# A change to a kernel

A Trainium2 kernel in raw Bass. Each change is traced through the code before it is run; then its result is given, and at the end why.

## The inputs

From the reference program:

~~~python
kernel_name = 'mk_macaron_d1_jaxref_r4_59a0f5'
~~~

The reference program's inputs, by name, type and shape:

~~~text
L0_attn_x: float32 [8, 1024, 256]
L0_attn_W: float32 [256, 256]
L0_attn_k_norm_w: float32 [16]
L0_attn_o_norm_w: float32 [256]
L0_attn_o_norm_b: float32 [256]
L0_attn_eta_raw: float32 [16]
L0_attn_lam_logit: float32 [16]
L0_ffn_wf: float32 [256, 256]
L0_ffn_uf: float32 [256, 256]
L0_ffn_bf: float32 [256]
L0_ffn_wi: float32 [256, 256]
L0_ffn_ui: float32 [256, 256]
L0_ffn_bi: float32 [256]
L0_ffn_wc: float32 [256, 256]
L0_ffn_uc: float32 [256, 256]
L0_ffn_bc: float32 [256]
L0_ffn_wo: float32 [256, 256]
L0_ffn_uo: float32 [256, 256]
L0_ffn_bo: float32 [256]
L0_ffn_in_c: float32 [256]
~~~

## The kernel

This version passes the check below. Parts that the changes do not touch are left out, as marked.

~~~python
from contextlib import ExitStack
import concourse.bass as bass
from concourse import mybir
F32 = mybir.dt.float32
I32 = mybir.dt.int32
ALU = mybir.AluOpType
ACT = mybir.ActivationFunctionType
AX = mybir.AxisListType
P = 128
B, L, D, H = 8, 1024, 256, 16
HD = D // H
KT = D // P
NB = L // P
C = 16
# ... lines 15 to 21 left out
WF, WI, WC, WO, WS, UF, UI, UC, UO = range(9)
class Link:
    def __init__(self, eng, sem, base):
        self.eng, self.sem, self.at = eng, sem, base
# ... lines 26 to 35 left out
def rsqrt(eng, link, y, x, a, src, eps, scale, ops):
    for k in ops:
        if k == 0:
            ins = eng.tensor_scalar(x, src, scale, eps, ALU.mult, ALU.add)
        elif k == 1:
            ins = eng.tensor_scalar(y.bitcast(I32), x.bitcast(I32), -0.5, MAGIC, ALU.mult, ALU.add)
        elif k % 3 == 2:
            ins = eng.tensor_tensor(a, y, y, ALU.mult)
        elif k % 3 == 0:
# ... lines 45 to 50 left out
class LayerNorm:
# ... lines 52 to 71 left out
    def apply(self, act, n, dst, src, tiles):
        act.wait_ge(self.found, (n + 1) * LN_OPS)
        for b in tiles:
            act.activation(dst[:, b, :], src[:, b, :], ACT.Identity, bias=self.nm[:, b:b + 1],
                           scale=self.rs[:, b:b + 1]).then_inc(self.applied, 1)
class Block:
    def __init__(self, n):
        self.n, self.p = n, n % 2
        self.real = 0 <= n < NB
        self.reuses = n >= 2
        self.landed = 16 * (n // 2 + 1)
        self.quarters_landed = 4 * self.landed
    def ahead(self, d):
        return Block(self.n + d)
def wait_pos(eng, sem, value):
    if value > 0:
        eng.wait_ge(sem, value)
# ... lines 89 to 103 stand in the diff
TILE = 8
SOLO = 6
JOIN = TILE * SOLO
FIRST_HOP = JOIN + 1
SECOND = TILE * NB
AT_POST = TILE
END = SECOND + TILE * NB + 3
# ... lines 111 to 116 stand in the diff
    table, counts, turn, behind_hop, ahead_of_hop = {}, [0] * 8, {}, {}, {}
    last_hop = None
    def put(bank, *key):
        table[key] = (bank, counts[bank])
        counts[bank] += 1
        if bank >= 4:
            behind_hop[key] = last_hop
    def singles(banks, *keys):
        for key in keys:
            k = turn.get(banks, 0)
            put(banks[k % len(banks)], *key)
            turn[banks] = k + 1
    def pairs(banks, *keys):
        for key in keys:
            for par in range(2):
                put(banks[par], *key, par)
# ... lines 133 to 139 stand in the diff
        elif name == "al":
            singles((4, 5), ("al", n))
        elif name in ("v01", "v23"):
            singles((4, 5), *four("v", n, (0, 1) if name == "v01" else (2, 3)))
        elif name in GRAMS:
            pairs((6, 7), ("g", n, int(name[1])))
        elif name in UNITS:
            m = int(name[2])
            put(6 + m % 2, "ta", n, m)
    singles((4, 5), *four("fr1", 0))
    for b in range(SOLO):
# ... lines 151 to 167 stand in the diff
        n = b - NB
        if t == 0 and n < NB:
            singles((4, 5) if i == JOIN else (2,), *four(*(("fr1", b) if n < 0 else ("fr2", n)), (2, 3)))
# ... lines 171 to 183 stand in the diff
def build(nc, x, weights, cols, rows, lanes, out):
    ctx = ExitStack()
    with ctx:
        def sb(name, shape):
# ... lines 188 to 190 left out
        x1_d = nc.dram_tensor("x1_scratch", (NB, P, B, D), F32).ap()
        xs_d = nc.dram_tensor("xs_scratch", (CHUNKS, P, LS * 32), F32).ap()
        kg_d = nc.dram_tensor("kg_scratch", (NB, P, 2 * P * HD), F32).ap()
        e_d = nc.dram_tensor("e_scratch", (2, P, P * HD), F32).ap()
        alpha_d = nc.dram_tensor("alpha_scratch", (NB, P, P), F32).ap()
# ... lines 196 to 218 left out
        rms = sb("rms", [P, P])
        BD = B * D
# ... lines 221 to 252 left out
        bank = [Bank(k, ps[k], sem) for k in range(8)]
        FILL, BEHIND_HOP, AHEAD_OF_HOP = fill_table()
        z_done = sem("p2_z_done")
        def refill(pe, *key):
            k, o = FILL[key]
            wait_pos(pe, bank[k].read, o)
            if BEHIND_HOP.get(key) is not None:
                pe.wait_ge(z_done, SETS * min(BEHIND_HOP[key] + 1, HOPS - 1))
            return bank[k]
        def filled(eng, *key):
            k, o = FILL[key]
            eng.wait_ge(bank[k].full, o + 1)
            return bank[k]
        def emptied(eng, *key):
            k, o = FILL[key]
            eng.wait_ge(bank[k].read, o + 1)
# ... lines 269 to 271 left out
        GATES = [(w, u, j * D + m * P, m) for w, u, j in ((WF, UF, 0), (WI, UI, 1)) for m in range(KT)]
        CAND = [(WC, UC, m * P, m) for m in range(KT)]
        XMM = [(0, w, col, m, k) for w, _, col, m in GATES for k in range(KT)] + \
# ... lines 275 to 277 left out
        NX, FI = len(XMM), len(GATES) * KT
        class Ffn:
            def __init__(self, tag, fr, ct, hs, solo, stats, xnT):
# ... lines 281 to 286 left out
                self.h_full = sem(f"{tag}_h_full")
# ... lines 288 to 290 left out
            def g_b(self, b):
                return [ps[2], ps[3]] if b.n < self.solo else [ps[1]]
            def h_b(self, b):
# ... lines 294 to 296 left out
            def pe_front(self, pe, b, fills):
                for j in fills:
                    r, k = j // 2, j % 2
                    pe.wait_ge(self.ln.applied, 8 * b.n + 4 * r + 4)
                    dst = refill(pe, self.fr, b.n, j)
                    for e in range(4):
                        mm = pe.transpose(dst.ps[:, e * P:(e + 1) * P], xn[:, 4 * r + e, k * P:(k + 1) * P], ident)
                    mm.then_inc(dst.full, 1)
            def act_front(self, act, b, fills):
                for j in fills:
                    r, k = j // 2, j % 2
                    if j in (0, 2):
                        wait_pos(act, self.h_full, 4 * (b.n - len(self.xnT)) + 2 + j)
# ... lines 310 to 312 left out
            def act_apply(self, act, b, tiles):
                if b.n > 0:
                    filled(act, self.fr, b.n - 1, 3)
                self.ln.apply(act, b.n, xn, xt[b.p], tiles)
            def pe_step(self, pe, b, t, lo=0, hi=2 * NX):
                fi_b, g_b = self.fi_b(b), self.g_b(b)
                turns = len(fi_b)
                banks = (fi_b[t % turns], g_b[t % turns])
                full = (self.fi_full, self.g_full)
                for x in range(lo, hi):
                    if t == 0 and x >= NX:
                        break
                    g, w, col, m, k = (XMM + CMM)[x]
                    if x == 0:
                        if t in (0, 4):
                            emptied(pe, self.fr, b.n, t // 2)
                            emptied(pe, self.fr, b.n, t // 2 + 1)
                        if t < turns:
                            wait_pos(pe, self.h_read, 5 * (b.n - 1) + self.freed(b, t))
                        else:
                            pe.wait_ge(self.fi_read, 8 * b.n + t - turns + 1)
                    if x == FI and t > 0:
                        wait_pos(pe, self.g_read, 8 * b.n + t - turns + 1)
                    if x == NX:
                        pe.wait_ge(self.c_done, 8 * b.n + t)
                    rhs = self.xnT[b.n % len(self.xnT)][:, k, t, :] if x < NX else cst[:, k * P:(k + 1) * P]
                    mm = pe.matmul(banks[g][:, col:col + P], wt[:, w, k, m * P:(m + 1) * P], rhs,
                                   start=(x in (0, FI)), stop=(k == KT - 1 and (t == 0 or x >= NX)),
                                   skip_group_check=True)
                    last = x + (NX if t == 0 else 0)
                    if last in (NX + FI - 1, 2 * NX - 1):
                        mm.then_inc(full[g], 1)
            def act_step(self, act, b, t, parts=(0, 1)):
                q = t % 2
                fi_b, g_b = self.fi_b(b), self.g_b(b)
                fi, gb = fi_b[t % len(fi_b)], g_b[t % len(g_b)]
                bias = bias0 if t == 0 else colv
                if 0 in parts:
# ... lines 351 to 358 left out
                if 1 in parts:
# ... lines 360 to 364 left out
            def dve_step(self, dve, b, t, parts=(0, 1)):
                q = t % 2
                if 0 in parts:
# ... lines 368 to 376 left out
                if 1 in parts:
# ... lines 378 to 381 left out
            def pe_cterm(self, pe, b):
                pe.wait_ge(self.c_done, 8 * b.n + 8)
                dst = refill(pe, self.ct, b.n)
                for k in range(KT):
# ... lines 386 to 404 stand in the diff
                dve.tensor_tensor(cterm, src.ps[:, 0:D], rowv[:, 0, :], ALU.add).then_inc(src.read, 1)
            def dve_h(self, dve, b, j):
                dve.wait_ge(self.h_full, 4 * b.n + j + 1)
                emptied(dve, self.ct, b.n)
                wait_pos(dve, self.x_done, 4 * b.n + j + 1 - len(self.hs))
                dve.tensor_tensor(self.hs[j % len(self.hs)], self.h_b(b)[j].rearrange("p (e d) -> p e d", e=2),
                                  cterm.unsqueeze(1).to_broadcast([P, 2, D]), ALU.add).then_inc(self.h_read, 2 if j == 0 else 1)
            def act_h(self, act, b, j):
                act.wait_ge(self.h_read, 5 * b.n + j + 2)
                h = self.hs[j % len(self.hs)]
                act.activation(h, h, ACT.Tanh).then_inc(self.h_act, 1)
            def dve_x(self, dve, b, j):
                dve.wait_ge(self.h_act, 4 * b.n + j + 1)
                v = xt[b.p][:, 2 * j:2 * j + 2, :]
                dve.scalar_tensor_tensor(out=v, in0=self.hs[j % len(self.hs)], scalar=0.5, in1=v,
                                         op0=ALU.mult, op1=ALU.add).then_inc(self.x_done, 1)
        ff = Ffn("f1", "fr1", "ct1", hs, SOLO, stats_buf[0], [cols_of(io[:, BD:2 * BD])])
        x_out = by_turns("p1_x_out")
        kg_out, xs_stored, alpha_out = sem("p1_kg_out"), sem("p1_xs_stored"), sem("p1_alpha_out")
        ln2 = LayerNorm(stats_buf[1], "p1_ln2", sem)
        sq_done, ms_done, key_done, kg_done, halves, g_half, solved = (
            sem(f"p1_{k}") for k in ("sq_done", "ms_done", "key_done", "kg_done", "halves", "g_half", "solved"))
        KEY_OPS, KG_OPS = 2, 4
        MS_OPS = 1 + RSQRT_OPS
        SOLVE = 2 + 2 * (C - 2)
# ... lines 430 to 441 left out
        def gram_of(f, par):
            gh, pp = f // 2, f % 2
            v = gram.rearrange("p (g r e) i -> p g r e i", r=4, e=2)
            return v[:, 8 * gh:8 * gh + 8, 2 * pp + par, :, :]
        def fills_of(name):
            return (0, 1) if name.endswith("01") else (2, 3)
# ... lines 448 to 456 stand in the diff
                ff.ln.stats_bn(dve, n, xt[b.p], bn_buf[3])
            elif name == "lc1":
                ff.ln.coefficients_bn(dve, n, bn_buf[3])
            elif name == "sums":
                dve.wait_ge(sq_done, n + 1)
                wait_pos(dve, key_done, KEY_OPS * n)
                link(dve.tensor_reduce(rms, by_head(key_half), AX.X, ALU.add))
            elif name == "rms":
# ... lines 465 to 467 left out
                rsqrt(dve, link, rms, rms_x, rms_a, rms, RMS_EPS, 1.0 / HD, range(RSQRT_OPS))
            elif name == "key":
# ... lines 470 to 472 left out
                dve.tensor_tensor(by_head(key_rows), by_head(key_rows), rms.unsqueeze(2).to_broadcast([P, P, HD]), ALU.mult).then_inc(key_done, 1)
            elif name == "keys":
                dve.wait_ge(key_done, KEY_OPS * n + 1)
                if n >= 2:
                    filled(dve, "ta", n - 2, 6)
                    filled(dve, "ta", n - 2, 7)
                dve.tensor_tensor(kv_of(n).rearrange("p (b h) w -> p b h w", h=H)[:, :, :, 0:HD], key_rows.rearrange("p (b h d) -> p b h d", h=H, d=HD),
# ... lines 480 to 487 stand in the diff
                    filled(dve, "g", n, 1, 0)
                    filled(dve, "g", n, 1, 1)
                for e in range(2):
                    dve.tensor_scalar(keyTm[:, e, :, :], keyT[:, 8 * gh:8 * gh + 8, :], w_mask[:, e:e + 1], None, ALU.mult).then_inc(halves, 1)
            elif name in GRAMS:
                f = int(name[1])
                for par in range(2):
                    dve.wait_ge(g_half, 8 * n + 2 * f + par + 1)
                    src = filled(dve, "g", n, f, par)
                    dve.scalar_tensor_tensor(out=gram_of(f, par),
                                             in0=src.ps.rearrange("p (g e i) -> p g e i", e=2, i=2 * C)[:, :, :, C:2 * C],
                                             scalar=mask[:, 1:2], in1=gram_of(f, par),
                                             op0=ALU.mult, op1=ALU.add).then_inc(src.read, 1)
        def prep_pool(pool, n, name):
            if name == "keys":
                wait_pos(pool, kg_out, 64 * n)
                pool.wait_ge(key_done, KEY_OPS * n + 1)
                for r in range(KG_OPS):
                    pool.tensor_tensor(kg_rows.rearrange("p (b h w) -> p b h w", h=H, w=2 * HD)[:, 2 * r:2 * r + 2, :, 0:HD],
# ... lines 507 to 512 stand in the diff
                else:
                    pe.wait_ge(ln2.applied, 8 * n + 8)
                for j in pair_of(name):
                    r, k = j // 2, j % 2
                    dst = refill(pe, "lt", n, j)
                    for e in range(4):
                        mm = pe.transpose(dst.ps[:, e * P:(e + 1) * P], xn2[:, 4 * r + e, k * P:(k + 1) * P], ident)
                    mm.then_inc(dst.full, 1)
            elif name in ("v01", "v23"):
                for j in fills_of(name):
                    if j == 0:
                        emptied(pe, "lt", n, 2)
                        emptied(pe, "lt", n, 3)
                    dst = refill(pe, "v", n, j)
                    for e in range(2):
                        for k in range(KT):
                            mm = pe.matmul(dst.ps[:, e * D:(e + 1) * D], xn2T[:, k, 2 * j + e, :], wt[:, WS, k, :],
                                           start=(e == 0 and k == 0), stop=(k == KT - 1), skip_group_check=True)
                    mm.then_inc(dst.full, 1)
            elif name in ("kt0", "kt1"):
                if name == "kt0":
                    pe.wait_ge(key_done, KEY_OPS * n + 1)
                for j in pair_of(name):
                    dst = refill(pe, "kt", n, j)
                    for e in range(4):
# ... lines 538 to 550 stand in the diff
                        tok = slice(32 * q, 32 * q + 32)
# ... lines 552 to 561 stand in the diff
                ln2.apply(act, n, xn2, xt[b.p], range(8))
            elif name in ("ap0", "ap1"):
                ff.act_apply(act, b, range(4 * int(name[2]), 4 * int(name[2]) + 4))
            elif name in ("lt0", "lt1"):
# ... lines 566 to 569 left out
            elif name == "square":
                act.activation(key_half, key_rows, ACT.Square).then_inc(sq_done, 1)
            elif name in ("v01", "v23"):
                for j in fills_of(name):
                    src = filled(act, "v", n, j)
                    if j == 0 and n >= 2:
                        filled(act, "ta", n - 2, 6)
                        filled(act, "ta", n - 2, 7)
                    act.copy(kv_of(n)[:, 32 * j:32 * j + 32, HD:2 * HD], by_head(src.ps)).then_inc(src.read, 1)
            elif name in ("kt0", "kt1"):
                for j in pair_of(name):
                    src = filled(act, "kt", n, j)
                    act.copy(keyT[:, 4 * j:4 * j + 4, :], src.ps.rearrange("p (g t) -> p g t", t=P)).then_inc(src.read, 1)
            elif name in GRAMS:
# ... lines 584 to 587 left out
                for par in range(2):
                    src = filled(act, "g", n, f, par)
                    act.activation(gram_of(f, par), src.ps.rearrange("p (g e i) -> p g e i", e=2, i=2 * C)[:, :, :, 0:C],
                                   ACT.Copy, scale=mask[:, 0:1]).then_inc(g_half, 1)
        INV = {"inv1": range(C - 2, 10, -1), "inv2": range(10, 4, -1), "inv3": range(4, 0, -1)}
# ... lines 593 to 596 left out
        def xs_of(m):
            kh, par = m // 2 % 2, m % 2
            return xs_rows[:, par, 16 * kh:16 * kh + 16, :]
        def solve_dve(dve, n, name):
            base = n * SOLVE
            if name in ("gt0", "gt1"):
# ... lines 603 to 608 left out
            if name == "gt1":
                link = Link(dve, solved, base)
                emptied(dve, "gt", n, 2)
                emptied(dve, "gt", n, 3)
# ... lines 613 to 615 left out
            for m in INV.get(name, ()):
                link = Link(dve, solved, base + 2 + 2 * (C - 2 - m))
# ... lines 618 to 624 left out
            if name in ("tt0", "tt1"):
                if n > 0:
                    filled(dve, "ta", n - 1, 6)
                    filled(dve, "ta", n - 1, 7)
                for j in pair_of(name)[1:]:
                    src = filled(dve, "tt", n, j)
# ... lines 631 to 637 stand in the diff
                dve.tensor_scalar(xs_of(m), src.ps.rearrange("p (k t) -> p k t", t=32), w_x, None, ALU.mult).then_inc(src.read, 1)
        def solve_act(act, n, name):
            if name == "al":
                src = filled(act, "al", n)
                wait_pos(act, alpha_out, 16 * n)
                act.copy(alpha[:, 2, :], src.ps[:, 0:P]).then_inc(src.read, 1)
            if name in ("tt0", "tt1"):
                if n > 0:
                    filled(act, "ta", n - 1, 6)
                    filled(act, "ta", n - 1, 7)
                for j in pair_of(name)[:1]:
                    src = filled(act, "tt", n, j)
# ... lines 650 to 656 stand in the diff
                act.activation(xs_of(m), src.ps.rearrange("p (k t) -> p k t", t=32), ACT.Copy, scale=w_x).then_inc(src.read, 1)
        def solve_pe(pe, n, name):
            if name in ("gt0", "gt1"):
                emptied(pe, "g", n, 3, 0)
                emptied(pe, "g", n, 3, 1)
                v = gram.rearrange("p l i -> p i l")
                for j in pair_of(name):
                    dst = refill(pe, "gt", n, j)
                    for e in range(4):
                        mm = pe.transpose(dst.ps[:, e * P:(e + 1) * P], v[:, 4 * j + e, :], ident)
                    mm.then_inc(dst.full, 1)
            if name == "al":
                pe.wait_ge(solved, n * SOLVE + 1)
                dst = refill(pe, "al", n)
                pe.transpose(dst.ps[:, 0:P], alpha_l, ident).then_inc(dst.full, 1)
            if name in ("tt0", "tt1"):
                pe.wait_ge(solved, (n + 1) * SOLVE)
                v = inv.rearrange("p (t i) -> p i t", i=C)
                for j in pair_of(name):
                    dst = refill(pe, "tt", n, j)
# ... lines 677 to 700 stand in the diff
            for behind, name in names:
                if 0 <= b.n - behind < NB:
                    prep(eng, b.n - behind, name)
                    solve(eng, b.n - behind, name)
        def nothing(eng, n, name):
# ... lines 706 to 710 left out
        def load_x(sp, b, quarters):
            for j in quarters:
                sp.wait_ge(ln2.applied, 8 * (b.n - 2) + 2 * j + 2)
                sp.wait_ge(x_out[b.p], b.ahead(-2).quarters_landed)
                sp.dma_start(xt[b.p][:, 2 * j:2 * j + 2, :], x_v[b.n][:, 2 * j:2 * j + 2, :]).then_inc(x_in[b.p], 16)
        def store_kg(sp, b, quarters):
            for j in quarters:
                part = slice(j * 2 * BD // 4, (j + 1) * 2 * BD // 4)
                sp.wait_ge(kg_done, KG_OPS * b.n + j + 1)
                sp.dma_start(kg_d[b.n][:, part], kg_rows[:, part]).then_inc(kg_out, 16)
        def store_alpha(sp, b):
            emptied(sp, "al", b.n)
            sp.dma_start(alpha_d[b.n], alpha[:, 2, :]).then_inc(alpha_out, 16)
        def store_xs(sp, b, qp):
            for m in range(4 * qp, 4 * qp + 4):
                emptied(sp, "ta", b.n, m)
            for r in range(2):
                sp.dma_start(xs_d[Q * b.n + 2 * qp + r], xs_out[:, r * C * LS * 2:(r + 1) * C * LS * 2]).then_inc(xs_stored, 16)
        def transfers(sp, b, t):
            prep, solve, stored = b.ahead(-1), b.ahead(-2), b.ahead(-3)
            if t in (0, 4) and stored.real:
                store_xs(sp, stored, t // 4)
            if t in (0, 1) and prep.real:
                store_x1(sp, prep, (2 * t, 2 * t + 1))
            if t in (2, 3) and prep.real and prep.ahead(2).real:
                load_x(sp, prep.ahead(2), (2 * t - 4, 2 * t - 3))
            if t == 3 and solve.real:
                store_alpha(sp, solve)
            if t in (6, 7) and prep.real:
                store_kg(sp, prep, (2 * t - 12, 2 * t - 11))
        def first_sp(sp):
            for b in blocks(SOLO):
                for t in range(TILE):
                    wait_pos(sp, ff.c_done, 8 * b.n + t)
                    transfers(sp, b, t)
# ... lines 746 to 760 stand in the diff
                ff.dve_x(dve, b, 0)
# ... lines 762 to 805 stand in the diff
                 0, stats_buf[2], [cols_of(io[:, BD:2 * BD]), cols_of(late[:, 0:BD])])
        ln3 = LayerNorm(stats_buf[3], "p2_ln", sem)
        E_BANK = ps[3]
        S_BANKS = psum[:, 4 * 512:8 * 512].rearrange("p (k w) -> p k w", w=SETS * HD)
# ... lines 810 to 831 left out
        def hop_states_pe(pe, s):
            j, a = divmod(s, 2)
            if s == 0:
                pe.wait_ge(ff.h_read, 5 * SOLO)
# ... lines 836 to 838 left out
            for kk in range(8):
                for g in range(Q):
                    k = 8 * g + kk
                    mm = pe.matmul(E_BANK[32 * g:32 * g + 32, 64 * kk:64 * kk + 64], xs_cols[:, k, C * a:C * a + 2 * C], zbd[:, k, :],
                                   start=True, stop=True, skip_group_check=True)
            mm.then_inc(ks_full, 1)
        def hop_update_pe(pe, s):
# ... lines 846 to 848 left out
            for k in range(4, 8):
                wait_pos(pe, bank[k].read, AHEAD_OF_HOP[s][k])
            pe.wait_ge(e_done, s + 1)
            pe.wait_ge(kg_in[a], 64 * (j + 1))
            for kk in range(8):
                for g in range(Q):
                    k = 8 * g + kk
                    mm = pe.matmul(S_BANKS[:, k, :], kgb[32 * g:32 * g + 32, a, P * kk:P * kk + P], es[a][32 * g:32 * g + 32, 64 * kk:64 * kk + 64],
                                   start=True, stop=True, skip_group_check=True)
            mm.then_inc(kte_full, 1)
# ... lines 859 to 893 left out
        def post_dve(dve, i):
            b, u = post_of(i)
            if b is None:
# ... lines 897 to 907 left out
            elif u == 2:
                ln3.coefficients_bn(dve, n, bn_buf[1])
            elif u == 5:
# ... lines 911 to 913 left out
        def post_act(act, i, half):
            b, u = post_of(i)
            if b is None:
                return
            tiles = range(4 * half, 4 * half + 4)
            if u == 3:
                ln3.apply(act, b.n, xn, xn, tiles)
            elif u == 6:
                fg.ln.apply(act, b.n, xn, xt[b.p], tiles)
        def post_pool(pool, i):
            b, u = post_of(i)
            if b is None:
# ... lines 926 to 937 left out
        def step_of(i):
            b, t = divmod(i, TILE)
            if b < NB:
                return ff, Block(b), t
            return (fg, Block(b - NB), t) if b < 2 * NB else (None, None, t)
        def ending(i):
            b, t = divmod(i, TILE)
            if t != 0 or i == JOIN or b > 2 * NB:
                return None, None
            return (ff, Block(b - 1)) if b <= NB else (fg, Block(b - 1 - NB))
        def starting(i):
            f, b, t = step_of(i + 1)
            return (f, b) if f is not None and t == 0 else (None, None)
        def period_of(i, part):
            b, t = divmod(i, TILE)
            return Block(b), PERIOD[t][part]
        def second_pe(pe):
            for i in range(JOIN, END):
# ... lines 956 to 958 left out
                new, nxt = starting(i)
                if s is not None:
                    hop_states_pe(pe, s)
                for r in range(2):
                    if done is not None:
                        old.pe_h(pe, done, 2 + r)
                    if t == 0 and f is not None and r == 0:
                        f.pe_front(pe, b, (2,))
                if i == SECOND:
                    pe.wait_ge(ff.h_read, 5 * NB)
                if f is not None:
                    f.pe_step(pe, b, t, *((0, NX) if t == 0 else (NX, NX + FI)))
                if t == 0 and f is not None:
                    f.pe_front(pe, b, (3,))
                if s is not None:
# ... lines 974 to 993 stand in the diff
                f, b, t = step_of(i)
                s = hop_at(i)
                old, done = ending(i)
                new, nxt = starting(i)
                if s is not None:
                    hop_act(act, s)
                post_act(act, i, 0)
                if t == 0 and f is not None:
                    if i == SECOND:
                        act.wait_ge(ff.h_full, 4 * NB)
                    f.act_front(act, b, (2,))
                if f is not None:
                    f.act_step(act, b, t, (0,))
                    if t == 0:
                        f.act_front(act, b, (3,))
                if s is not None:
# ... lines 1010 to 1034 stand in the diff
        def second_dve(dve):
            for i in range(JOIN, END):
                f, b, t = step_of(i)
                s = hop_at(i)
                old, done = ending(i)
                if i == SECOND + TILE:
                    dve.wait_ge(kg_out, 64 * NB)
                if done is not None:
                    for j in (2, 3):
                        if old is ff:
                            ff.dve_x(dve, done, j - 2)
                        old.dve_h(dve, done, j)
                if f is not None:
                    f.dve_step(dve, b, t, (0,))
                if s is not None:
# ... lines 1050 to 1073 stand in the diff
                load_kg(sp, s)
            for i in range(JOIN, END):
                b, t = divmod(i, TILE)
                s = hop_at(i)
                cur, u = post_of(i)
                if u == 0:
# ... lines 1080 to 1082 left out
                    if n == 0:
                        filled(sp, "fr1", NB - 1, 3)
                    else:
                        filled(sp, "fr2", n - 1, 3)
# ... lines 1087 to 1090 left out
                if s is not None:
# ... lines 1092 to 1095 left out
                prep = Block(b - 1)
                transfers(sp, Block(b), t)
                if t == 1 and prep.real and not prep.ahead(2).real:
                    sp.wait_ge(ln2.applied, 8 * (prep.n + 1))
                    sp.wait_ge(x_out[prep.p], prep.quarters_landed)
                    sp.dma_start(xt[prep.p], x1_d[prep.n + 2 - NB]).then_inc(x1_in[prep.p], 16)
                n = b - 1 - NB
# ... lines 1103 to 1105 left out
                if t == 2 and n >= 0 and n + 2 < NB:
                    sp.wait_ge(o_out[n % 2], Block(n).landed)
                    sp.dma_start(xt[n % 2], x1_d[n + 2]).then_inc(x1_in[n % 2], 16)
            for p in range(2):
                sp.wait_ge(o_out[p], 16 * (NB // 2))
# ... lines 1111 to 1113 left out
        def tables_dve(dve, t):
# ... lines 1115 to 1132 left out
            elif t == 1:
# ... lines 1134 to 1185 left out
        def tables_pe(pe):
            dst = refill(pe, "tab", 0)
            pe.wait_ge(cs, TAB_OPS)
            for k in range(3):
                mm = pe.transpose(dst.ps[:, k * P:(k + 1) * P], spread3[k], ident)
            mm.then_inc(dst.full, 1)
        with nc.Block() as block:
# ... lines 1193 to 1216 left out
            def _(pe):
                pe.wait_ge(w_in, 16 * 9)
                pe.wait_ge(v_in, 48)
                for g, u in enumerate((UF, UI, UC)):
                    for m in range(KT):
                        for k in range(KT):
                            mm = pe.matmul(ps[0][:, g * KT + m:g * KT + m + 1], wt[:, u, k, m * P:(m + 1) * P],
                                           colv[:, 3, k:k + 1], start=(k == 0), stop=(k == KT - 1))
                mm.then_inc(cu, 1)
# ... lines 1226 to 1280 left out
~~~

## The check

Each version is built for the chip and then run in the instruction-level simulator with its race detector on. The run must end, and the outputs must be finite and agree with the reference within bounds. A version can fail by a data race, a semaphore race, a deadlock, NaN or inf, wrong values, a read of memory that it has not written, or a refusal by the build. The simulator fills memory that was never written with NaN and refuses most reads of bytes that still belong to an earlier tile.

## Change 1, to the kernel above

~~~diff
--- before.py
+++ after.py
@@ -89,15 +89,15 @@
 class Bank:
     def __init__(self, k, ps, sem):
         self.ps, self.full, self.read = ps, sem(f"bank{k}_full"), sem(f"bank{k}_read")
-PERIOD = {0: ([(2, "g3")], [(1, "ln2")]),
-          1: ([(3, "ta4"), (2, "gt0")], [(2, "gt1"), (3, "ta5"), (2, "inv1"), (1, "apply")]),
-          2: ([(1, "lt0"), (3, "ta6")], [(1, "lt1"), (2, "al"), (1, "square"), (2, "inv2")]),
-          3: ([(3, "ta7"), (1, "v01")], [(1, "v23"), (2, "inv3"), (1, "sums")]),
-          4: ([(2, "tt0")], [(2, "tt1"), (1, "rms"), (1, "key")]),
-          5: ([(2, "ta0")], [(1, "keys"), (2, "ta1"), (-1, "ln1")]),
-          6: ([(1, "kt0"), (2, "ta2")], [(1, "kt1"), (1, "km0"), (-1, "lc1")]),
-          7: ([(1, "g0"), (-1, "ap0")], [(1, "g1"), (1, "km1"), (-1, "ap1")])}
-LAST_GRAM, LAST_UNIT = [(1, "g2")], [(2, "ta3")]
+PERIOD = {0: ([(2, "g3ab")], [(2, "g3cd")], [], [(1, "ln2_late")]),
+          1: ([(2, "gt0")], [(3, "ta4ab"), (1, "lc2")], [(3, "ta4cd")], [(2, "gt1"), (2, "inv1"), (1, "apply")]),
+          2: ([(3, "ta5ab")], [(3, "ta5cd")], [(3, "ta6ab")], [(3, "ta6cd"), (1, "lt0"), (2, "inv2")]),
+          3: ([(1, "lt1"), (1, "square")], [(3, "ta7ab")], [(3, "ta7cd"), (2, "al")], [(1, "v01"), (2, "inv3")]),
+          4: ([(1, "v23"), (1, "sums")], [(1, "rms")], [(2, "tt0")], [(2, "tt1"), (1, "key")]),
+          5: ([(1, "keys"), (2, "ta0ab")], [(2, "ta0cd")], [(2, "ta1ab")], [(2, "ta1cd"), (-1, "ln1")]),
+          6: ([(1, "kt0"), (-1, "lc1")], [(2, "ta2ab")], [(2, "ta2cd"), (1, "km0")], [(1, "kt1"), (-1, "ap0")]),
+          7: ([(1, "g0ab")], [(1, "g0cd"), (-1, "ap1")], [(1, "g1ab")], [(1, "g1cd"), (1, "km1")])}
+CLOSE = ([(1, "g2ab")], [(1, "g2cd")], [(2, "ta3ab")], [(2, "ta3cd")])
 GRAMS = ("g0", "g1", "g2", "g3")
 UNITS = tuple(f"ta{m}" for m in range(8))
 HOPS = 2 * CHUNKS
@@ -111,6 +111,9 @@
 def hop_at(i):
     s = i - FIRST_HOP
     return s if 0 <= s < HOPS else None
+def unit_of(name):
+    base = name.rstrip("abcd")
+    return base, name[len(base):]
 def pair_of(name):
     return (0, 1) if name.endswith("0") else (2, 3)
 def fill_table():
@@ -133,7 +136,8 @@
     def four(name, n, js=range(4)):
         return [(name, n, j) for j in js]
     def piece(name, n):
-        if not 0 <= n < NB:
+        name, parts = unit_of(name)
+        if not 0 <= n < NB or (parts and "a" not in parts):
             return
         if name[:2] in ("gt", "tt", "lt", "kt"):
             singles((4, 5), *four(name[:2], n, pair_of(name)))
@@ -151,17 +155,16 @@
         for t in range(TILE):
             if t == 0 and b > 0:
                 singles((4, 5), *four("fr1", b, (2, 3)))
-            for behind, name in PERIOD[t][0]:
+            for part in range(4):
+                if (b, t, part) == (0, 4, 3):
+                    singles((4, 5), ("tab", 0))
+                for behind, name in PERIOD[t][part]:
+                    piece(name, b - behind)
+        for part in range(4):
+            if part == 2:
+                singles((4, 5), *four("fr1", b + 1, (0, 1)))
+            for behind, name in CLOSE[part]:
                 piece(name, b - behind)
-            if (b, t) == (0, 4):
-                singles((4, 5), ("tab", 0))
-            for behind, name in PERIOD[t][1]:
-                piece(name, b - behind)
-        for behind, name in LAST_GRAM:
-            piece(name, b - behind)
-        singles((4, 5), *four("fr1", b + 1, (0, 1)))
-        for behind, name in LAST_UNIT:
-            piece(name, b - behind)
         singles((4, 5), ("ct1", b))
     for i in range(JOIN, END):
         b, t = divmod(i, TILE)
@@ -171,13 +174,15 @@
         if hop_at(i) is not None:
             last_hop = hop_at(i)
             ahead_of_hop[last_hop] = list(counts)
-        for behind, name in PERIOD[t][0] + PERIOD[t][1] + (LAST_GRAM if t == TILE - 1 else []):
-            piece(name, b - behind)
+        for part in range(4):
+            for behind, name in PERIOD[t][part]:
+                piece(name, b - behind)
         if t == TILE - 1:
-            if n + 1 < NB:
-                singles((4, 5), *four(*(("fr1", b + 1) if n + 1 < 0 else ("fr2", n + 1)), (0, 1)))
-            for behind, name in LAST_UNIT:
-                piece(name, b - behind)
+            for part in range(4):
+                if part == 2 and n + 1 < NB:
+                    singles((4, 5), *four(*(("fr1", b + 1) if n + 1 < 0 else ("fr2", n + 1)), (0, 1)))
+                for behind, name in CLOSE[part]:
+                    piece(name, b - behind)
             if n < NB:
                 singles((2,), ("ct1", b) if n < 0 else ("ct2", n))
     return table, behind_hop, ahead_of_hop
@@ -386,19 +391,20 @@
                     mm = pe.matmul(dst.ps[:, 0:D], cst[:, k * P:(k + 1) * P], wt[:, UO, k, :],
                                    start=(k == 0), stop=(k == KT - 1))
                 mm.then_inc(dst.full, 1)
-            def pe_h(self, pe, b, j):
-                if j == 0:
+            def pe_h(self, pe, b, j, halves=(0, 1)):
+                if j == 0 and 0 in halves:
                     pe.wait_ge(self.fi_read, 8 * b.n + 8)
                 h_b = self.h_b(b)
-                if h_b[j] is self.g_b(b)[-1]:
+                if 0 in halves and h_b[j] is self.g_b(b)[-1]:
                     pe.wait_ge(self.g_read, 8 * b.n + 8)
-                if j >= 2 and h_b[j] is h_b[j - 2]:
+                if 0 in halves and j >= 2 and h_b[j] is h_b[j - 2]:
                     pe.wait_ge(self.h_read, 5 * b.n + j)
-                for e in range(2):
+                for e in halves:
                     for k in range(KT):
                         mm = pe.matmul(h_b[j][:, e * D:(e + 1) * D], self.xnT[b.n % len(self.xnT)][:, k, 2 * j + e, :], wt[:, WO, k, :],
                                        start=(e == 0 and k == 0), stop=(k == KT - 1), skip_group_check=True)
-                mm.then_inc(self.h_full, 1)
+                if 1 in halves:
+                    mm.then_inc(self.h_full, 1)
             def dve_cterm(self, dve, b):
                 src = filled(dve, self.ct, b.n)
                 wait_pos(dve, self.h_read, 5 * b.n)
@@ -448,9 +454,13 @@
         def prep_dve(dve, n, name):
             b = Block(n)
             link = Link(dve, ms_done, n * MS_OPS)
-            if name == "ln2":
+            name, parts = unit_of(name)
+            if name in GRAMS and "d" not in parts:
+                return
+            if name == "ln2" or (name == "ln2_late" and n >= SOLO):
                 dve.wait_ge(ff.x_done, 4 * (n + 1))
                 ln2.stats_bn(dve, n, xt[b.p], bn_buf[0])
+            elif name == "lc2":
                 ln2.coefficients_bn(dve, n, bn_buf[0])
             elif name == "ln1":
                 dve.wait_ge(x_in[b.p], b.quarters_landed)
@@ -480,8 +490,8 @@
                                   lam_tok.unsqueeze(1).unsqueeze(3).to_broadcast([P, B, H, HD]), ALU.mult).then_inc(key_done, 1)
             elif name in ("km0", "km1"):
                 gh = int(name[2])
-                emptied(dve, "kt", n, 2)
-                emptied(dve, "kt", n, 3)
+                emptied(dve, "kt", n, 2 * gh)
+                emptied(dve, "kt", n, 2 * gh + 1)
                 if gh == 0:
                     dve.wait_ge(ms_done, n * MS_OPS + 1)
                 else:
@@ -507,6 +517,7 @@
                                        key_rows.rearrange("p (b h d) -> p b h d", h=H, d=HD)[:, 2 * r:2 * r + 2, :, :],
                                        g_tok.unsqueeze(1).unsqueeze(3).to_broadcast([P, 2, H, HD]), ALU.mult).then_inc(kg_done, 1)
         def prep_pe(pe, n, name):
+            name, parts = unit_of(name)
             if name in ("lt0", "lt1"):
                 if name == "lt0":
                     pe.wait_ge(ln2.applied, 8 * n + 4)
@@ -538,13 +549,16 @@
                         mm = pe.transpose(dst.ps[:, e * P:(e + 1) * P], key_rows[:, (4 * j + e) * P:(4 * j + e + 1) * P], ident)
                     mm.then_inc(dst.full, 1)
             elif name in GRAMS:
-                gram_pe(pe, n, int(name[1]))
-        def gram_pe(pe, n, f):
+                gram_pe(pe, n, int(name[1]), parts)
+        def gram_pe(pe, n, f, parts):
             gh, pp = f // 2, f % 2
-            pe.wait_ge(halves, 4 * n + 2 * gh + 2)
-            dst = [refill(pe, "g", n, f, par) for par in range(2)]
+            if "a" in parts:
+                pe.wait_ge(halves, 4 * n + 2 * gh + 2)
+                dst = [refill(pe, "g", n, f, par) for par in range(2)]
+            else:
+                dst = [bank[FILL["g", n, f, par][0]] for par in range(2)]
             mm = [None, None]
-            for g in range(8):
+            for g in [2 * "abcd".index(part) + e for part in parts for e in range(2)]:
                 for q in range(Q):
                     for par in range(2):
                         row = slice(32 * (2 * pp + par), 32 * (2 * pp + par) + 32)
@@ -552,10 +566,14 @@
                         mm[par] = pe.matmul(dst[par].ps[tok, 64 * g:64 * g + 64].rearrange("p (e i) -> p e i", e=2),
                                             keyT[row, 8 * gh + g, tok], keyTm[row, :, g, tok],
                                             start=True, stop=True, skip_group_check=True)
-            for par in range(2):
-                mm[par].then_inc(dst[par].full, 1)
+            if "d" in parts:
+                for par in range(2):
+                    mm[par].then_inc(dst[par].full, 1)
         def prep_act(act, n, name):
             b = Block(n)
+            name, parts = unit_of(name)
+            if name in GRAMS and "d" not in parts:
+                return
             if name == "apply":
                 if n > 0:
                     filled(act, "gt", n - 1, 3)
@@ -631,7 +649,8 @@
                     for a in range(2):
                         ins = dve.tensor_scalar(invT_of(a, j), src.ps.rearrange("p (i l) -> p i l", i=4), mask[:, a:a + 1], None, ALU.mult)
                     ins.then_inc(src.read, 1)
-            if name in UNITS and int(name[2]) % 2 == 1:
+            name, parts = unit_of(name)
+            if name in UNITS and "d" in parts and int(name[2]) % 2 == 1:
                 m = int(name[2])
                 src = filled(dve, "ta", n, m)
                 wait_pos(dve, xs_stored, 32 * (2 * n + m // 4))
@@ -650,7 +669,8 @@
                     for a in range(2):
                         ins = act.activation(invT_of(a, j), src.ps.rearrange("p (i l) -> p i l", i=4), ACT.Copy, scale=mask[:, a:a + 1])
                     ins.then_inc(src.read, 1)
-            if name in UNITS and int(name[2]) % 2 == 0:
+            name, parts = unit_of(name)
+            if name in UNITS and "d" in parts and int(name[2]) % 2 == 0:
                 m = int(name[2])
                 src = filled(act, "ta", n, m)
                 wait_pos(act, xs_stored, 32 * (2 * n + m // 4))
@@ -677,24 +697,26 @@
                     for e in range(4):
                         mm = pe.transpose(dst.ps[:, e * P:(e + 1) * P], v[:, 4 * j + e, :], ident)
                     mm.then_inc(dst.full, 1)
+            name, parts = unit_of(name)
             if name in UNITS:
                 m = int(name[2])
-                if m == 0:
+                if m == 0 and "a" in parts:
                     emptied(pe, "tt", n, 2)
                     emptied(pe, "tt", n, 3)
                     pe.wait_ge(key_done, KEY_OPS * (n + 1))
                     emptied(pe, "v", n, 2)
                     emptied(pe, "v", n, 3)
                 qp, kh, par = m // 4, m // 2 % 2, m % 2
-                dst = refill(pe, "ta", n, m)
+                dst = refill(pe, "ta", n, m) if "a" in parts else bank[FILL["ta", n, m][0]]
                 tok = slice(32 * (2 * qp + par), 32 * (2 * qp + par) + 32)
-                for k in range(16):
+                for k in [4 * "abcd".index(part) + r for part in parts for r in range(4)]:
                     for c in range(SETS):
                         lane = SETS * (16 * kh + k) + c
                         mm = pe.matmul(dst.ps[32 * c:32 * c + 32, 32 * k:32 * k + 32],
                                        kv_of(n)[tok, lane, :], invT[tok, lane, :],
                                        start=True, stop=True, skip_group_check=True)
-                mm.then_inc(dst.full, 1)
+                if "d" in parts:
+                    mm.then_inc(dst.full, 1)
         def blocks(count):
             return [Block(i) for i in range(count)]
         def pieces(eng, b, names, prep, solve):
@@ -746,15 +768,14 @@
         def first_dve(dve):
             for b in blocks(SOLO):
                 for t in range(8):
-                    pieces(dve, b, PERIOD[t][0], prep_dve, solve_dve)
+                    for part in (0, 1):
+                        pieces(dve, b, PERIOD[t][part], prep_dve, solve_dve)
                     ff.dve_step(dve, b, t)
                     if b.n == 0:
                         tables_dve(dve, t)
-                    if t == 0 and b.ahead(-1).real:
-                        for j in (2, 3):
-                            ff.dve_x(dve, b.ahead(-1), j)
-                    pieces(dve, b, PERIOD[t][1], prep_dve, solve_dve)
-                pieces(dve, b, LAST_GRAM + LAST_UNIT, prep_dve, solve_dve)
+                    for part in (2, 3):
+                        pieces(dve, b, PERIOD[t][part], prep_dve, solve_dve)
+                pieces(dve, b, CLOSE[1], prep_dve, solve_dve)
                 ff.dve_cterm(dve, b)
                 ff.dve_h(dve, b, 0)
                 ff.dve_h(dve, b, 1)
@@ -762,44 +783,52 @@
                 ff.dve_h(dve, b, 2)
                 ff.dve_x(dve, b, 1)
                 ff.dve_h(dve, b, 3)
+                ff.dve_x(dve, b, 2)
+                pieces(dve, b, CLOSE[3], prep_dve, solve_dve)
+                ff.dve_x(dve, b, 3)
+                prep_dve(dve, b.n, "ln2")
         def first_pool(pool):
             for b in blocks(SOLO):
                 for t in range(8):
-                    pieces(pool, b, PERIOD[t][1], prep_pool, nothing)
+                    pieces(pool, b, PERIOD[t][0], prep_pool, nothing)
         def first_pe(pe):
             for b in blocks(SOLO):
                 for t in range(8):
-                    ff.pe_step(pe, b, t, 0, NX)
+                    ff.pe_step(pe, b, t, 0, 6)
+                    pieces(pe, b, PERIOD[t][0], prep_pe, solve_pe)
+                    ff.pe_step(pe, b, t, 6, NX)
                     if t == 0 and b.n > 0:
                         ff.pe_front(pe, b, (2, 3))
-                    pieces(pe, b, PERIOD[t][0], prep_pe, solve_pe)
-                    ff.pe_step(pe, b, t, NX, 2 * NX)
+                    pieces(pe, b, PERIOD[t][1], prep_pe, solve_pe)
+                    ff.pe_step(pe, b, t, NX, NX + 6)
+                    pieces(pe, b, PERIOD[t][2], prep_pe, solve_pe)
+                    ff.pe_step(pe, b, t, NX + 6, 2 * NX)
                     if (b.n, t) == (0, 4):
                         tables_pe(pe)
-                    pieces(pe, b, PERIOD[t][1], prep_pe, solve_pe)
+                    pieces(pe, b, PERIOD[t][3], prep_pe, solve_pe)
                 ff.pe_h(pe, b, 0)
-                pieces(pe, b, LAST_GRAM, prep_pe, solve_pe)
+                pieces(pe, b, CLOSE[0], prep_pe, solve_pe)
                 ff.pe_h(pe, b, 1)
+                pieces(pe, b, CLOSE[1], prep_pe, solve_pe)
                 ff.pe_front(pe, b.ahead(1), (0, 1))
-                pieces(pe, b, LAST_UNIT, prep_pe, solve_pe)
                 ff.pe_h(pe, b, 2)
+                pieces(pe, b, CLOSE[2], prep_pe, solve_pe)
                 ff.pe_cterm(pe, b)
                 ff.pe_h(pe, b, 3)
+                pieces(pe, b, CLOSE[3], prep_pe, solve_pe)
         def first_act(act):
             for b in blocks(SOLO):
                 for t in range(8):
+                    pieces(act, b, PERIOD[t][0], prep_act, solve_act)
                     if t == 0 and b.n > 0:
                         ff.act_front(act, b, (2, 3))
-                    pieces(act, b, PERIOD[t][0], prep_act, solve_act)
+                    pieces(act, b, PERIOD[t][1], prep_act, solve_act)
                     ff.act_step(act, b, t)
-                    if t == 0 and b.n > 0:
-                        for j in (2, 3):
-                            ff.act_h(act, b.ahead(-1), j)
-                    pieces(act, b, PERIOD[t][1], prep_act, solve_act)
-                pieces(act, b, LAST_GRAM, prep_act, solve_act)
+                    for part in (2, 3):
+                        pieces(act, b, PERIOD[t][part], prep_act, solve_act)
+                pieces(act, b, CLOSE[1], prep_act, solve_act)
                 ff.act_front(act, b.ahead(1), (0, 1))
-                pieces(act, b, LAST_UNIT, prep_act, solve_act)
-                for j in (0, 1):
+                for j in range(4):
                     ff.act_h(act, b, j)
         late = kg_rows
         fg = Ffn("f2", "fr2", "ct2", hs + [late[:, BD + k * 512:BD + (k + 1) * 512].rearrange("p (e d) -> p e d", e=2) for k in range(2)],
@@ -974,20 +1003,17 @@
                     hop_update_pe(pe, s)
                 if f is not None and t > 0:
                     f.pe_step(pe, b, t, NX + FI, 2 * NX)
-                if f is not None and t < 7:
-                    f.pe_step(pe, b, t + 1, 0, FI)
-                pieces(pe, *period_of(i, 0), prep_pe, solve_pe)
-                if f is not None and t < 7:
-                    f.pe_step(pe, b, t + 1, FI, NX)
+                for part in range(4):
+                    if f is not None and t < 7:
+                        f.pe_step(pe, b, t + 1, 3 * part, 3 * part + 3)
+                    elif f is not None:
+                        f.pe_h(pe, b, part // 2, (part % 2,))
+                    pieces(pe, *period_of(i, part), prep_pe, solve_pe)
                 if f is not None and t == 7:
-                    f.pe_h(pe, b, 0)
-                pieces(pe, *period_of(i, 1), prep_pe, solve_pe)
-                if f is not None and t == 7:
-                    f.pe_h(pe, b, 1)
-                    pieces(pe, Block(i // TILE), LAST_GRAM, prep_pe, solve_pe)
-                    if nxt is not None:
-                        new.pe_front(pe, nxt, (0, 1))
-                    pieces(pe, Block(i // TILE), LAST_UNIT, prep_pe, solve_pe)
+                    for part in range(4):
+                        if part == 2 and nxt is not None:
+                            new.pe_front(pe, nxt, (0, 1))
+                        pieces(pe, Block(i // TILE), CLOSE[part], prep_pe, solve_pe)
                     f.pe_cterm(pe, b)
         def second_act(act):
             for i in range(JOIN, END):
@@ -1010,25 +1036,20 @@
                     state_act(act, s)
                 if f is not None:
                     f.act_step(act, b, t, (1,))
-                if i == JOIN:
-                    for j in (2, 3):
-                        ff.act_h(act, Block(SOLO - 1), j)
                 if done is not None:
                     for j in (2, 3) if old is ff else range(4):
                         old.act_h(act, done, j)
-                for part in range(2):
+                for part in range(4):
                     pieces(act, *period_of(i, part), prep_act, solve_act)
                 post_act(act, i, 1)
                 if t == 7:
-                    pieces(act, Block(i // TILE), LAST_GRAM, prep_act, solve_act)
+                    pieces(act, Block(i // TILE), CLOSE[1], prep_act, solve_act)
                 if nxt is not None:
                     if i == SECOND - 1:
                         act.wait_ge(ff.h_full, 4 * (NB - 1) + 2)
                     if new is fg and nxt.n == 1:
                         act.wait_ge(kg_out, 64 * NB)
                     new.act_front(act, nxt, (0, 1))
-                if t == 7:
-                    pieces(act, Block(i // TILE), LAST_UNIT, prep_act, solve_act)
                 if t == 7 and f is ff:
                     for j in (0, 1):
                         ff.act_h(act, b, j)
@@ -1050,24 +1071,22 @@
                     state_dve(dve, s)
                 if f is not None:
                     f.dve_step(dve, b, t, (1,))
-                if i == JOIN:
-                    for j in (2, 3):
-                        ff.dve_x(dve, Block(SOLO - 1), j)
                 if done is not None:
                     for j in (2, 3) if old is ff else range(4):
                         old.dve_x(dve, done, j)
                 post_dve(dve, i)
-                for part in range(2):
+                for part in range(4):
                     pieces(dve, *period_of(i, part), prep_dve, solve_dve)
                 if t == 7 and f is not None:
-                    pieces(dve, Block(i // TILE), LAST_GRAM + LAST_UNIT, prep_dve, solve_dve)
+                    for part in (1, 3):
+                        pieces(dve, Block(i // TILE), CLOSE[part], prep_dve, solve_dve)
                     f.dve_cterm(dve, b)
                     for j in (0, 1):
                         f.dve_h(dve, b, j)
         def second_pool(pool):
             for i in range(JOIN, END):
                 post_pool(pool, i)
-                pieces(pool, *period_of(i, 1), prep_pool, nothing)
+                pieces(pool, *period_of(i, 0), prep_pool, nothing)
         def second_sp(sp):
             for s in range(2):
                 load_xs(sp, s)
~~~

### Trace

1. The hunks in order.
   - `PERIOD`/`CLOSE`: four parts per turn; grams and units are cut into `ab`/`cd`, some pieces change turn, and `ln2` splits into `ln2`/`ln2_late` and `lc2`.
   - `unit_of`, `piece`, `fill_table`: fill numbers for banks 4 to 7 follow the new order, one fill per `a` part.
   - `pe_h`: gains `halves`; touches h banks and `h_full`.
   - `prep_dve`: stats and coefficients are separated (`bn_buf[0]`); `km0` waits on kt 0,1 only.
   - `gram_pe` and units: split over `g` (0-7) and `k` (0-15), with one `full` increment at `d`.
   - First phase: new interleaving; `act_h`/`dve_x` 2,3 move to the block's own end; pool reads part 0.
   - Second phase: steps of three matmuls, halves of `pe_h`, `CLOSE`, and the JOIN leftovers removed.

2. Names. `name.rstrip("abcd")` turns `g3ab` into `g3`,`ab` and `ta4cd` into `ta4`,`cd`. `al`, `apply`, `square`, `ln2_late` and `lc2` end in letters or digits outside the set. `pieces` passes the original string to both `prep` and `solve`, so the local rebinding leaks nowhere. Closed.

3. Does each split fill cover its elements? For grams, `2 * "abcd".index(part) + e` gives 0-3 then 4-7. For units, `4 * index + r` gives 0-7 then 8-15. The `cd` call takes `bank[FILL[...][0]]` without a wait, the bank already being owned since `ab`. Consumers return unless `"d" in parts`, and `full` rises once, at `d`. By the Trainium skill's TensorE page, matmuls complete in program order, so this increment also covers `ab`. Each write has `start=True` and does not accumulate, so clearing bits in a bank does no harm. Closed.

4. Do table order and PE order agree per bank?
   - First phase, t=0: the table puts fr1 2,3 (banks 4/5) ahead of g3 (6/7), while PE does g3ab first. The banks are disjoint, so no count differs.
   - Block 0, t=4: `tab` is before part 3, and PE calls `tables_pe` before part 3.
   - t=3: lt1, al, v01 on both sides.
   - End: g2, fr1(b+1) 0,1, then ta3, ct1. PE does `CLOSE[1]`, `pe_front`, `CLOSE[2]`, cterm, `CLOSE[3]`; the last is only `ta3cd`, which is no new fill.
   - Second phase: fr sits at part 2 of `CLOSE` on both sides, ct after. Closed.

5. Can a hop on banks 4-7 fall between `ab` and `cd`? Every pair lies inside one turn: ta4 in parts 1,2 of t=1; ta6 in 2,3 of t=2; ta7 in 1,2 of t=3; ta3 in `CLOSE`. `hop_update_pe` runs before that turn's pieces. `ahead_of_hop` counts only earlier fills, whose readers all run in earlier turns. Closed.

6. The changed `km0` wait. `km0` reads `keyT[:, 0:8]`, and kt 0,1 write `4*j:4*j+4`, exactly 0:8. `km1` waits on kt 2,3 for 8:16. g0 reads `keyT[row, 0..7]` after `halves` 4n+2; g2 reads 8..15 after 4n+4. Could `keyTm` still be read by g3 of n-1? g3(n-1) is at t=0 of the same block, and kt0 is issued after it on PE, so `emptied(kt, n, 0)` follows it. The old wait would now have held `km0` (6, part 2) for kt1 (6, part 3), after it; the new one does not. The wait on `ms_done` n*MS_OPS+1 remains. Closed.

7. Liveness, first phase, middle block b.
   - t=0: g3ab needs `halves` from km1 of the previous block. ACT front 2,3 then g3cd; DVE waits `g_half`.
   - t=1: lc2 (part 1) precedes apply (part 3), which follows gt1.
   - t=2/3: lt0 is read in 2 part 3; lt1 and square follow in 3 part 0; inv3 in 3 part 3.
   - t=4: tt0 waits `(n + 1) * SOLVE`, met by inv3 from t=3; key comes last.
   - t=5: ta0 needs tt 2,3 read at t=4.
   - t=6: kt0 needs `key_done` 2n+1 from t=4.
   - t=7: g0 needs km0; g1ab needs g0's banks read, which ACT and DVE do in part 1, before step 7.
   
   No engine waits on something it issues later. Closed.

8. The block's end, n=0. PE: h0, g2ab, h1, g2cd, front(1; 0,1), h2, ta3ab, cterm, h3, ta3cd. ACT: g2, front 0,1 (`h_full` 2 for j=0, 3 for j=1), act_h 0..3. Front j=1 needs `h_full` ≥ 4*(1-1)+2+... only if `j in (0, 2)`, so j=1 has no such wait; the 3 just written is corrected here. DVE: g2, cterm, h0, h1, x0, h2, x1, h3, x2, ta3, x3, ln2. Front 0,1 writes the half of xnT holding tiles 0-3 (r=0), and h2,h3 read tiles 4-7. ta3 needs bank 7, freed by DVE's g2 read. act_h 3 needs `h_read` 5, given by dve_h 3 (2+1+1+1). Last block 5 ends with `h_read` 30, which `hop_states_pe` awaits. The removed JOIN blocks are thereby accounted for. Closed.

9. Is ln2 run once per block? n=0..5 at the end of `first_dve`. `ln2_late` fires only for `n >= SOLO`: n=6 at i=56 and n=7 at i=64, after dve_x 0-3 of that block. `lc2` comes at t=1 each time. Stats of n follow DVE's `sums` of n-1, which waited `sq_done`; ACT's square came after lt1 was filled, hence after apply n-1. So the per-block buffers are not rewritten under a reader. What shares `bn_buf[0]` is left out; printed users take 1 and 3.

10. Square moved to t=3 with lt1, still after it. ACT's lt1 waits on fills that PE issued after `ln2.applied` 8n+8, so reading `key_rows` stays ordered if that is the normalised data. `key_half` and `keyTm` may share bytes, as the `ms_done` wait hints; square(n) at t=3 still follows g3(n-1) through the lt fills, and `sums` finishes before `km0`. Apply still waits for gt. Closed on the printed lines.

11. Stores and pool. Pool handles only `keys`, now in part 0 of t=5, and pool reads part 0 in both phases. `store_xs` at t=0 needs ta0-3, at t=4 ta4-7, both done by then. ta4 of n waits `xs_stored` 32(2n+1), served at t=0. `store_alpha` at t=3 just waits longer for `al`. Closed.

12. Second phase PE. `NX`=12, `FI`=8: slices 0-2, 3-5, 6-8, 9-11 cover x=0..11. x=8 waits `g_read` 8n+t+1, given inside step t before the pieces. At t=7, `pe_h(b, part // 2, (part % 2,))` yields halves 0,1 of j=0 then j=1, waits only on half 0, `h_full` only on half 1; `start` is set on e=0 only and clears bits, not data, and e=1 writes other columns, so e=1 keeps e=0. DVE reads ta3 in `CLOSE[3]` before cterm, and PE issues ta3cd before `pe_cterm`. Closed.

13. Weighing. No fault appears on the printed lines. The riskiest new access is `km0` starting after half of kt, closed by `emptied(dve, "kt", n, 2 * gh)` matching `keyT[:, 8 * gh:8 * gh + 8, :]`. The remaining risk is a left-out alias or wait, such as the life of `bn_buf[0]`. The forecast is that the version passes.

Verdict before the run: it passes the check (chance of passing: 82 in 100).

### Result

The version passed the check. It also gave the right result on a Trainium2 chip.

## Why change 1 passed

A near version deadlocked:

~~~text
DeadlockException: Deadlock detected!
simulate(): machine quiescent with 43 timeline(s) still parked — deadlock:
  core 0 I-10936: parked on SemWait { wait: SyncWait { sync_type: semaphore, id: 109, ant_name: Some("bank4_read"), wait_mode: sem_ge_imm, wait_value: Some(32), wait_reg: None }, receive_overhead_ns: 29 }
  core 0 I-2486: parked on SemWait { wait: SyncWait { sync_type: semaphore, id: 114, ant_name: Some("bank7_full"), wait_mode: sem_ge_imm, wait_value: Some(12), wait_reg: None }, receive_overhead_ns: 11 }
[cut]
~~~

From that version to this one:

~~~diff
--- before.py
+++ after.py
@@ -90,9 +90,9 @@
     def __init__(self, k, ps, sem):
         self.ps, self.full, self.read = ps, sem(f"bank{k}_full"), sem(f"bank{k}_read")
-PERIOD = {0: ([(2, "g3ab")], [(2, "g3cd")], [], [(1, "ln2_joined")]),
+PERIOD = {0: ([(2, "g3ab")], [(2, "g3cd")], [], [(1, "ln2_late")]),
           1: ([(2, "gt0")], [(3, "ta4ab"), (1, "lc2")], [(3, "ta4cd")], [(2, "gt1"), (2, "inv1"), (1, "apply")]),
-          2: ([(3, "ta5ab")], [(3, "ta5cd")], [(1, "lt0")], [(2, "al"), (2, "inv2")]),
-          3: ([(1, "lt1"), (1, "square")], [(3, "ta6ab")], [(1, "v01")], [(3, "ta6cd"), (1, "v23"), (2, "inv3")]),
-          4: ([(3, "ta7ab"), (1, "sums")], [(3, "ta7cd"), (1, "rms")], [(2, "tt0")], [(2, "tt1"), (1, "key")]),
+          2: ([(3, "ta5ab")], [(3, "ta5cd")], [(3, "ta6ab")], [(3, "ta6cd"), (1, "lt0"), (2, "inv2")]),
+          3: ([(1, "lt1"), (1, "square")], [(3, "ta7ab")], [(3, "ta7cd"), (2, "al")], [(1, "v01"), (2, "inv3")]),
+          4: ([(1, "v23"), (1, "sums")], [(1, "rms")], [(2, "tt0")], [(2, "tt1"), (1, "key")]),
           5: ([(1, "keys"), (2, "ta0ab")], [(2, "ta0cd")], [(2, "ta1ab")], [(2, "ta1cd"), (-1, "ln1")]),
           6: ([(1, "kt0"), (-1, "lc1")], [(2, "ta2ab")], [(2, "ta2cd"), (1, "km0")], [(1, "kt1"), (-1, "ap0")]),
@@ -458,5 +458,5 @@
             if name in GRAMS and "d" not in parts:
                 return
-            if name == "ln2" or (name == "ln2_joined" and n >= SOLO):
+            if name == "ln2" or (name == "ln2_late" and n >= SOLO):
                 dve.wait_ge(ff.x_done, 4 * (n + 1))
                 ln2.stats_bn(dve, n, xt[b.p], bn_buf[0])
~~~

The place most easily broken is the order of `ta7` and `v01`. Before ACT copies v fill 0 of block n, from n=2 on, it runs `filled(act, "ta", n - 2, 7)`, and PE supplies that fill. The kernel keeps `[(3, "ta7cd"), (2, "al")], [(1, "v01"), (2, "inv3")]` at t=3 and `v23` at t=4, so PE issues `ta7cd` before either v piece.

The near version put `v01` and `v23` at t=3 and `ta7ab`, `ta7cd` at t=4. At b=3, v(2) needs ta7(0). Bank 7 receives g0, g1, g2, g3 of 0, ta1(0), g0, g1, g2 of 1, ta3(0), g3(1), ta5(0), then ta7(0): the twelfth fill, matching `bank7_full` at 12. Banks 4 and 5 alternate; by the near table v2 of block 2 has index 64, hence bank 4 with order 32, matching `bank4_read` at 32.

PE therefore waits to refill for v2 until ACT reads v0, while ACT waits for the ta7 that PE issues only later. The message names no engines, but both values fit this pair. The deciding rule comes from the code: an in-order producer must issue what a reader awaits before it needs that reader's bank back. The kernel before the change listed `(3, "ta7"), (1, "v01")`. The rename of `ln2_joined` mends a separate fault: `unit_of` cuts that name to `ln2_joine`, so its branch in `prep_dve` could never run. That branch concerns only n of 6 and up, after the stop at b=3, so it did not make this deadlock.

The trace in hindsight. The forecast was right. Steps 4 and 7 carried the ordering, but step 7 listed the t=3 pieces without the ACT wait in `v01` for ta 6 and 7 of n-2, the dependency that deadlocked nearby. Step 13 named `km0` as riskiest; the near run points to `v01`.

Step 8 is false in "The block's end, n=0. PE: h0, g2ab": at b=0 `g2ab` maps to -1 and `ta3ab` to -2, so neither runs. g2 first runs at b=1, ta3 at b=2.

Step 12's "x=8 waits `g_read` 8n+t+1" rests on the left-out `fi_b`; step 9's `bn_buf[0]` life on left-out lines. The pass shows no failure from these in that run.

To carry over. When pieces of an in-order engine's schedule are moved, list every wait that a reader makes on an older fill before it frees a bank, and check that the producer issues that fill before it needs the bank again.
